# Prologue rebalanced across engines, and the transposed-mask stores moved to the GpSimd queue

A Trainium2 kernel in raw Bass, reviewed for correctness before it was run.

## The reference

~~~python
import numpy as np
import jax
import jax.numpy as jnp
def _softmax(x, axis=-1):
    return jax.nn.softmax(x, axis=axis)
def _gelu(x):
    return jax.nn.gelu(x, approximate=True)
def _silu(x):
    return jax.nn.silu(x)
def _sigmoid(x):
    return jax.nn.sigmoid(x)
def _layernorm(x, axis=-1, eps=1e-05):
    m = jnp.mean(x, axis=axis, keepdims=True)
    v = jnp.var(x, axis=axis, keepdims=True)
    return (x - m) / jnp.sqrt(v + eps)
def _scatter_add(tgt, idx, src, axis=0):
    return tgt.at[idx].add(src)
def _segment_sum(src, seg, n):
    return jax.ops.segment_sum(src, seg, n)
kernel_name = 'mk_adj_preln_d2_adj_r2_659172'
def setup_inputs(seed: int=0):
    np.random.seed(seed)
    _w = jnp.asarray
    def _rec_inputs():
        import jax
        import jax.numpy as jnp
        _gk = jax.random.key(seed)
        x = -0.0005207 + 1.001 * jax.random.normal(jax.random.fold_in(_gk, 1), (8192, 128), jnp.float32)
        _a = jax.random.bernoulli(jax.random.fold_in(_gk, 2), 0.00195312, (8192, 8192))
        _a = jnp.logical_or(_a, jnp.swapaxes(_a, -1, -2))
        _a = jnp.logical_or(_a, jnp.eye(8192, dtype=bool))
        _af = _a.astype(jnp.float32)
        adj = _af
        return (x, adj)
    x, adj = _rec_inputs()
    def _L0_gnn_setup():
        import jax, jax.numpy as jnp
        import numpy as np
        N = 4096
        D = 128
        ALPHA = 0.2
        NEG_INF = -9000000000000000.0
        key = jax.random.key(seed)
        k1, k2, k3, k4, k5, k6 = jax.random.split(key, 6)
        inputs = jax.random.normal(k1, (N, D), dtype=jnp.float32)
        adj = (jax.random.uniform(k2, (N, N)) < 32.0 / N).astype(jnp.float32)
        adj = jnp.maximum(adj, jnp.eye(N, dtype=jnp.float32))
        cmt_weight = jax.random.uniform(k3, (N, 1), dtype=jnp.float32)
        W = jax.random.normal(k4, (D, D), dtype=jnp.float32) * (1.0 / np.sqrt(D))
        a1 = jax.random.normal(k5, (D, 1), dtype=jnp.float32) * 0.1
        a2 = jax.random.normal(k6, (D, 1), dtype=jnp.float32) * 0.1
        return {'inputs': inputs, 'adj': adj, 'cmt_weight': cmt_weight, 'W': W, 'a1': a1, 'a2': a2}
    _L0_gnn_all = _L0_gnn_setup()
    _L0_gnn_in = {k: v for k, v in _L0_gnn_all.items() if k in ('cmt_weight', 'W', 'a1', 'a2')}
    del _L0_gnn_all
    def _L1_gnn_setup():
        import jax, jax.numpy as jnp
        import numpy as np
        N = 10000
        D = 128
        F = 128
        K = F // 8
        key = jax.random.key(seed)
        k1, k2, k3, k4, k5 = jax.random.split(key, 5)
        h = jax.random.normal(k1, (N, D), dtype=jnp.float32)
        adj = jax.random.uniform(k2, (N, N), dtype=jnp.float32)
        W1 = jax.random.normal(k3, (D, K), dtype=jnp.float32) * 0.05
        W2 = jax.random.normal(k4, (K, D, F), dtype=jnp.float32) * 0.05
        b = jax.random.normal(k5, (K, F), dtype=jnp.float32) * 0.05
        return {'h': h, 'adj': adj, 'W1': W1, 'W2': W2, 'b': b}
    _L1_gnn_all = _L1_gnn_setup()
    _L1_gnn_in = {k: v for k, v in _L1_gnn_all.items() if k in ('W1', 'W2', 'b')}
    del _L1_gnn_all
    return {'x': x, 'adj': adj, 'L0_gnn_cmt_weight': _L0_gnn_in['cmt_weight'], 'L0_gnn_W': _L0_gnn_in['W'], 'L0_gnn_a1': _L0_gnn_in['a1'], 'L0_gnn_a2': _L0_gnn_in['a2'], 'L1_gnn_W1': _L1_gnn_in['W1'], 'L1_gnn_W2': _L1_gnn_in['W2'], 'L1_gnn_b': _L1_gnn_in['b']}
def reference(x, adj, L0_gnn_cmt_weight, L0_gnn_W, L0_gnn_a1, L0_gnn_a2, L1_gnn_W1, L1_gnn_W2, L1_gnn_b):
    import jax
    import jax.numpy as jnp
    def _L0_gnn_ref(inputs, adj, cmt_weight, W, a1, a2):
        import jax, jax.numpy as jnp
        import numpy as np
        N = 4096
        D = 128
        ALPHA = 0.2
        NEG_INF = -9000000000000000.0
        Wh = inputs @ W
        f1 = Wh @ a1
        f2 = Wh @ a2
        e = jax.nn.leaky_relu(f1 + f2.T, negative_slope=ALPHA)
        scores = jnp.where(adj > 0, e, NEG_INF)
        att = jax.nn.softmax(scores, axis=-1)
        node_out = jax.nn.relu(att @ Wh)
        return node_out
    def _L1_gnn_ref(h, adj, W1, W2, b):
        import jax, jax.numpy as jnp
        import numpy as np
        N = 10000
        D = 128
        F = 128
        K = F // 8
        node = h @ W1
        hw = jnp.einsum('nc,kcf->nkf', h, W2)
        x = jnp.einsum('nk,nkf->nf', node, hw)
        x = adj @ x
        x = x + node @ b
        return jax.nn.relu(x)
    h = jnp.maximum(_layernorm(x, axis=-1), 0.0)
    x = x + _L0_gnn_ref(h, adj, L0_gnn_cmt_weight, L0_gnn_W, L0_gnn_a1, L0_gnn_a2)
    h = jnp.maximum(_layernorm(x, axis=-1), 0.0)
    x = x + _L1_gnn_ref(h, adj, L1_gnn_W1, L1_gnn_W2, L1_gnn_b)
    return x
_drawn_inputs = setup_inputs
def setup_inputs(seed=0):
    import zlib
    import numpy as np
    out = dict(_drawn_inputs(seed))
    spreads = {}
    factors = {'L0_gnn_a1': 6.427, 'L1_gnn_b': 6.357}
    for name, (base, spread) in spreads.items():
        noise = np.random.default_rng([zlib.crc32(name.encode()), seed]).standard_normal(out[name].shape)
        drawn = base * np.exp(spread * noise) if base else spread * noise
        out[name] = jnp.asarray(drawn.astype(out[name].dtype))
    for name, factor in factors.items():
        out[name] = (out[name] * factor).astype(out[name].dtype)
    return out
~~~

## The kernel before

This version passed the check below.

Parts that the change does not touch are left out, as marked.

~~~python
from contextlib import ExitStack
import concourse.bass as bass
from concourse import mybir
FP32 = mybir.dt.float32
BF16 = mybir.dt.bfloat16
FP32R = mybir.dt.float32r
U8 = mybir.dt.uint8
U16 = mybir.dt.uint16
ALU = mybir.AluOpType
ACT = mybir.ActivationFunctionType
AX = mybir.AxisListType
EPS = 1e-5
SLOPE = 0.2
EDGE = 64.0
def build(nc, x, adj, W, a1, a2, W1, W2, b, out):
    N, D = x.shape
    K = W1.shape[1]
    P = 128
    T = 8
    BLK = P * T
    NB = N // BLK
    NT = NB * T
    C = T // 2
    HB = 512
    IT = NB // 2
    HT = T // 2
    assert NB == T and BLK == 2 * HB and D == P
    SQ = 32
    A = P // SQ
    COLS = BLK // A
    GR = SQ * T
# ... lines 32 to 37 left out
    zrow_d = nc.dram_tensor("zrow_d", [NT, P], FP32).ap()
    maskT_d = nc.dram_tensor("maskT_d", [NB, NB, P, C * BLK], U16).ap()
    msg_d = nc.dram_tensor("msg_d", [P, NT, 2 * D], FP32R).ap()
    keep_d = nc.dram_tensor("keep_d", [P, NT, 2 * D], FP32).ap()
    credit_d = nc.dram_tensor("credit_d", [2, P], FP32).ap()
    ctx = ExitStack()
    with ctx:
        def sb(name, shape, dt=FP32):
            return ctx.enter_context(nc.sbuf_tensor(name, shape, dt))
        def bank(name):
            return ctx.enter_context(nc.psum_tensor(name, [P, HB], FP32))
        def sem(name):
            return ctx.enter_context(nc.semaphore(name))
# ... lines 51 to 115 left out
        ut_flat = ut[:, :, :].rearrange("p t f -> p (t f)")
        def rows_of(i):
            if i == 0:
                return xt[:, :, :]
# ... lines 120 to 124 left out
        def rows_of_pair(i):
            if i < 6:
                return spare[:, i - 2:i, :]
            return prod[:, :, :].rearrange("p (h t) f -> p h (t f)", h=2)
        def block_of(step):
            return (step + 1) % NB
        stat8 = p_sb[:, 3, 0:NT * 6].rearrange("p (t s) -> p t s", s=6)
# ... lines 132 to 150 left out
        ROW = D + 1
        GROUPS = [(0, 3), (3, 6), (6, 8)]
        NODE = h_ps[:, D:D + K]
        BIAS = h_ps[:, D + K:D + K + D]
# ... lines 155 to 227 left out
        PERIOD = 7
        ORDER = (5, 0, 1, 2, 3, 4, 6, 7)
# ... lines 230 to 236 left out
        first_act = act_count(True, NT, 0)
        def ends_block(jg):
            return isinstance(jg, int) and jg == IT - 1
        def attention_loop(eng, turn, start_block=None, end_block=None, alone=False, loads=False):
            def one_block(ib, finish, last):
                if start_block:
# ... lines 243 to 259 left out
            one_block(NB - 1, True, True)
        def load_quadrants(eng, ib, jg, c, quadrants):
            for a in quadrants:
                eng.dma_start(adj_sb[a * SQ:(a + 1) * SQ, c, :].rearrange("r (t n) -> r t n", n=2 * COLS),
                              adj_v[bass.ds(group(ib, c), 1), :, :, bass.ds(jg * 2 * BLK + a * 2 * COLS, 2 * COLS)]
                              .rearrange("g r t n -> (g r) t n")).then_inc(adj_in[c], 16)
        def load_x(eng, i, quadrants):
            for c in quadrants:
                eng.dma_start(rows_of(i)[c * SQ:(c + 1) * SQ, :, :], x_v[group(i, c)]).then_inc(x_in[i], 16)
        def load_x_pair(eng, i, quadrants):
            for c in quadrants:
                eng.dma_start(rows_of_pair(i)[c * SQ:(c + 1) * SQ, :, :],
                              x_v[group(i, c):group(i, c) + 2].rearrange("h r t f -> r h (t f)")).then_inc(x_in[i], 16)
        def load_xt(eng, pb):
            eng.wait_ge(mv_done, T * pb + 1)
            for c in range(A):
                eng.dma_start(xt[c * SQ:(c + 1) * SQ, :, :], x_v[bass.ds(group(pb, c), 1)]
                              .rearrange("g r t f -> (g r) t f")).then_inc(xt_in, 16)
        @block.sync
        def _(sp):
            sp.sem_inc(xt_in, 16 * A)
            load_x(sp, 1, (0, 1))
            for i in range(2, NB, 2):
                load_x_pair(sp, i, (0, 1))
            load_x(sp, 0, (0, 1))
            for c in range(A):
                load_quadrants(sp, 0, 0, c, (0, 1))
            def turn(i, ib, jg, rows=False):
                for c in range(A):
                    if isinstance(i, int) and i == 1:
                        sp.wait_ge(adj_cast[0][c], 1)
                    sp.wait_ge(adj_cast[1][c], i)
                    load_quadrants(sp, ib, jg, c, (0, 1))
                    if rows and c == 2:
                        load_xt(sp, ib - 1)
# ... lines 295 to 303 left out
            for c in range(A):
                sp.wait_ge(adj_cast[1][c], NB * IT)
            for p in range(2):
                sp.wait_ge(mt_stored[p], 16 * 2 * IT)
            def load_messages(s):
                o = ORDER[s]
# ... lines 310 to 326 left out
            def load_kept(ii):
                sp.wait_ge(out_ready, ii * 4 + 4)
                sp.dma_start(keeps[:, :, :], keep_d[:, bass.ds(2 * T * ii, 2 * T), :]).then_inc(keeps_in, 16)
            for s in range(4):
                load_masks(0, s)
            sp.wait_ge(squared, A * NB * NB)
            sp.wait_ge(kept, (ORDER[0] + 1) * T + 2)
            load_messages(0)
            for p in range(2):
                sp.wait_ge(mt_stored[p], 16 * NB * IT)
            for r in range(4):
                sp.wait_ge(p_used[r], 4 * NB * IT)
# ... lines 339 to 350 left out
        def _(pool):
            pool.sem_inc(prod_read, 1)
            pool.sem_inc(kept, 1)
            pool.memset(zeros16[:, :], 0.0).then_inc(consts, 1)
            pool.memset(eps[:, :], EPS).then_inc(consts, 1)
            pool.dma_start(w_sb[:, :], W).then_inc(par_in, 16)
            pool.dma_start(a12[:, 0:1], a1).then_inc(par_in, 16)
            pool.dma_start(a12[:, 1:2], a2).then_inc(par_in, 16)
            pool.memset(ident[:, :], 0.0).then_inc(consts, 1)
            pool.wait_ge(consts, 3)
            pool.affine_select(out=ident[:, :], in_=ident[:, :], compare_op=ALU.not_equal, fill=1.0, base=0,
                               pattern=[[-1, P]], channel_multiplier=1).then_inc(consts, 1)
            pool.memset(ones[:, :], 1.0).then_inc(consts, 1)
            pool.dma_start(b_sb[:, :], b).then_inc(par1_in, 16)
            pool.dma_start(wcat[:, K * D:K * D + K], W1).then_inc(par1_in, 16)
            pool.wait_ge(consts, 5)
            for r, stored in enumerate((msg_out[1], keep_out[1])):
                pool.dma_start(credit_d[r:r + 1, :], ones[0:1, :]).then_inc(stored, 16)
            def norm(i):
                pool.wait_ge(rstd8_done, i + 1)
                if i >= 2:
                    pool.wait_ge(xnT_done, 2 * (i - 1))
                for t in range(HT, T):
                    n = T * i + t
                    ins = pool.tensor_scalar(xn8[:, i % 2, t, :], rows_of(block_of(i))[:, t, :], mv8[:, n, 0:1], rstd8[:, n:n + 1],
                                             ALU.subtract, ALU.mult)
                ins.then_inc(xn8_pool, 1)
            norm(0)
            pool.wait_ge(setup_act, 2)
            pool.tensor_scalar(f1rep, ones[:, :], wa[:, 0:1], None, ALU.mult).then_inc(f1rep_done, 1)
            for i in range(1, NB):
                norm(i)
            pool.wait_ge(setup_dve, 12)
            pool.tensor_scalar(zcol[:, :], fcol[:, :, 0], gmm[:, 0:1], shifts[:, 2:3], ALU.add, ALU.min)\
                .then_inc(zcol_done, 1)
            pool.wait_ge(zcol_done, 1)
            pool.wait_ge(setup_act, 4)
            pool.tensor_copy(whx[:, :, D], bcol[:, :]).then_inc(b_set, 1)
            for stored in (msg_out[1], keep_out[1]):
                pool.wait_ge(stored, 16)
# ... lines 391 to 402 left out
            def finish_tile(p, u, m):
# ... lines 404 to 411 left out
                pool.wait_ge(cut_step, 2 * m + 1)
                pool.tensor_tensor(low, msg32[:, :], high.bitcast(FP32), ALU.subtract).then_inc(cut_step, 1)
                pool.wait_ge(cut_step, 2 * m + 2)
                pool.sem_inc(past_pool, 1)
                pool.dma_start(msg_d[:, bass.ds(m, 1), :].bitcast(FP32), msg[:, p:p + 1, :].bitcast(FP32))\
                    .then_inc(msg_out[p], 16)
                pool.wait_ge(node_copied, 2 * m + 3)
                pool.wait_ge(xn_done, m + 1)
                pool.sem_inc(past_pool, 1)
                pool.dma_start(keep_d[:, bass.ds(m, 1), :], keep[:, p:p + 1, :]).then_inc(keep_out[p], 16)
            def load_z(ib):
                pool.dma_start(zbf[:, bass.ds((ib % 2) * BLK, BLK)],
                               zrow_d[bass.ds(ib * T, T), :].rearrange("t p -> (t p)").partition_broadcast(P))\
                    .then_inc(zb_in, 16)
            pool.wait_ge(z_stored, 16)
            def start_block(ib, last):
                if not last:
                    if not (isinstance(ib, int) and ib == 0):
                        pool.wait_ge(zb_in, 16 * ib)
                    pool.wait_ge(p_ready, T * NB * ib)
                    load_z(ib + 1)
            def finish_block(ib):
                with pool.Fori(0, IT) as jg:
                    for p in range(2):
                        u = ib * IT + jg
                        finish_tile(p, u, 2 * u + p)
            start_block(0, False)
            with pool.Fori(0, NB - 2) as before:
                start_block(before + 1, False)
                finish_block(before)
            finish_block(NB - 2)
            for r in range(4):
                pool.wait_ge(p_used[r], 4 * NB * IT)
            for p in range(2):
                pool.wait_ge(mt_stored[p], 16 * NB * IT)
            pool.wait_ge(squared, A * NB * NB)
            for mi in range(T):
                u, p, m = (NB - 1) * IT + mi // 2, mi % 2, (NB - 1) * T + mi
# ... lines 450 to 459 left out
                pool.wait_ge(cut_step, 2 * m + 1)
                pool.tensor_tensor(msgs[:, m, 1, :], msg32[:, :], msgs[:, m, 0, :].bitcast(FP32), ALU.subtract)\
                    .then_inc(cut_step, 1)
                pool.wait_ge(node_copied, 2 * m + 3)
                pool.wait_ge(xn_done, m + 1)
                pool.dma_start(keep_d[:, m:m + 1, :], keep[:, p:p + 1, :]).then_inc(keep_out[p], 16)
            pool.wait_ge(keep_out[1], 16 * (IT * NB + 1))
            pool.sem_inc(kept, 1)
        @block.scalar
        def _(act):
            load_x(act, 1, (2, 3))
            for i in range(2, 6, 2):
                load_x_pair(act, i, (2, 3))
            act.sem_inc(node_copied, 1)
            act.sem_inc(hw_scaled[0], 1)
            act.sem_inc(hw_scaled[1], 1)
            act.wait_ge(consts, 2)
            act.activation(std[:, :], eps[:, :], ACT.Sqrt)
            load_x_pair(act, 6, (2, 3))
            load_x(act, 0, (2, 3))
            load_quadrants(act, 0, 0, 0, (2, 3))
            act.sem_inc(out_stored, 128)
            def deviation(i):
                act.wait_ge(mv8_done, i + 1)
                act.activation(std8[:, T * i:T * (i + 1)], mv8[:, T * i:T * (i + 1), 1], ACT.Sqrt, bias=eps[:, :])\
                   .then_inc(std8_done, 1)
            def relu_x(i, halves=(0, 1)):
                for g in halves:
                    act.wait_ge(xnT_done, 2 * i + g + 1)
                    if i >= 2:
                        act.wait_ge(wh_done, 3 * (i - 2) + 2 + g)
                    act.activation(hT4[:, i % 2, g, :], mt_ps[g][:, :], ACT.Relu,
                                   accum_out=hsum[:, 2 * i + g:2 * i + g + 1]).then_inc(hT_done, 1)
            def take_wh(i):
                for g, (t0, t1) in enumerate(GROUPS):
                    act.wait_ge(wh_done, 3 * i + g + 1)
                    row = T * block_of(i)
                    act.activation(whx[:, row + t0:row + t1, :].rearrange("p t f -> p (t f)"),
                                   ot_ps[g][:, 0:(t1 - t0) * (D + 2)], ACT.Copy).then_inc(wh_copied, 1)
            def load_upper(i, c):
                if isinstance(i, int) and i >= NB * IT:
                    return
                if isinstance(i, int) and i == 1:
                    act.wait_ge(adj_cast[0][c], 1)
                act.wait_ge(adj_cast[1][c], i)
                load_quadrants(act, i // IT, i % IT, c, (2, 3))
            def cast(c, h, count, squared_before):
                act.wait_ge(adj_in[c], 16 * A * count)
                act.wait_ge(squared, squared_before)
                act.activation(m8[:, h, c, :].rearrange("p (t n) -> p t n", n=COLS), adj_halves[:, c, :, h, :],
                               ACT.Copy, scale=EDGE).then_inc(adj_cast[h][c], 1)
            deviation(0)
            load_quadrants(act, 0, 0, 1, (2, 3))
            act.wait_ge(setup_pe, 1)
            act.activation(tr_sb[:, :], u_ps[:, 0:D], ACT.Copy).then_inc(setup_act, 1)
            act.wait_ge(setup_pe, 2)
            act.activation(wa[:, :], h_ps[:, 0:2], ACT.Copy).then_inc(setup_act, 1)
            relu_x(0, (0,))
            deviation(1)
            relu_x(0, (1,))
            for i in range(NB):
                if i + 2 < NB:
                    deviation(i + 2)
                if i + 1 < NB:
                    relu_x(i + 1)
                take_wh(i)
                if i < 2:
                    load_quadrants(act, 0, 0, 2 + i, (2, 3))
            act.wait_ge(setup_pe, 3)
            act.activation(w1T, mt_ps[1][0:K, 0:D], ACT.Copy).then_inc(setup_act, 1)
            cast(3, 0, 1, 0)
            act.activation(std[:, :], eps[:, :], ACT.Exp)
            act.wait_ge(setup_dve, 12)
            act.activation(bcol[:, :], fcol[:, :, 1], ACT.Exp, bias=shifts[:, 0:1]).then_inc(setup_act, 1)
            act.activation(qcol[:, :], fcol[:, :, 1], ACT.Exp, bias=shifts[:, 1:2], scale=SLOPE - 1.0)\
               .then_inc(setup_act, 1)
            for h in range(2):
                act.wait_ge(zrow_done, h + 1)
                act.activation(zbf[:, h * HB:(h + 1) * HB], zrow[:, h * HB:(h + 1) * HB], ACT.Exp, scale=1.0 - SLOPE)\
                   .then_inc(z0_copied, 1)
            act.wait_ge(zcol_done, 1)
            act.activation(zcol[:, :], zcol[:, :], ACT.Exp, scale=1.0 - SLOPE).then_inc(setup_act, 1)
            for c in range(A):
                if c >= 2:
                    cast(c, 1, 1, 0)
                if c < 3:
                    load_upper(1, c)
            act.activation(std[:, :], eps[:, :], ACT.Sqrt)
            act.wait_ge(setup_pe, 7)
            act.activation(wcat[:, K * D + K:], mt_ps[1][:, D:2 * D], ACT.Copy).then_inc(setup_act, 1)
            act.wait_ge(setup_pe, 8)
            act.activation(whsum[:, :], mt_ps[1][:, 2 * D:3 * D], ACT.Copy).then_inc(setup_act, 1)
            act.activation(zT[:, :], h_ps[0:NT, D:D + P], ACT.Copy).then_inc(setup_act, 1)
            act.wait_ge(setup_act, 9)
            act.dma_start(zrow_d, zT[:, :]).then_inc(z_stored, 16)
            def relu_h(m):
                act.wait_ge(hps_done, m + 2)
                act.activation(hT[:, :], h_ps[:, 0:D], ACT.Relu).then_inc(h_done, 1)
            def finish_tile(k, p, u, m, t, pb, cast_ahead=None, relu_done=False):
                if k == 1:
                    act.wait_ge(mv_done, m + 2)
                    act.activation(std[:, :], mv[:, 1:2], ACT.Sqrt, bias=eps[:, :]).then_inc(std_done, 1)
                if k == 2:
                    if cast_ahead:
                        cast_ahead()
                if k == 2:
                    if not relu_done:
                        relu_h(m)
                    act.wait_ge(node_done, m + 1)
                    act.activation(node[:, :], NODE, ACT.Copy).then_inc(node_copied, 1)
                    act.wait_ge(kept, m + 1)
                    act.activation(keep[:, p, D:2 * D], BIAS, ACT.Copy).then_inc(node_copied, 1)
                    act.wait_ge(node_copied, 2 * m + 3)
                    act.wait_ge(prod_read, m + 1)
                if k >= 2:
                    for g in ((0, 1) if k == 2 else (2, 3)):
                        act.wait_ge(hw_done, 4 * m + g + 1)
                        for j in range(4):
                            head = 4 * g + j
                            ins = act.activation(prod[:, head, :], hw_ps[g % 2][:, j * D:(j + 1) * D], ACT.Copy,
                                                 scale=node[:, head:head + 1])
                        ins.then_inc(hw_scaled[g % 2], 1)
            def copy_sums(ib):
                if not (isinstance(ib, int) and ib == 0):
                    act.wait_ge(u_read, T * ib)
                    act.wait_ge(den_read, ib)
                for h, (t0, t1) in enumerate(GROUPS):
# ... lines 587 to 590 left out
                    act.activation(ut[:, t0:t1, :].rearrange("p t f -> p (t f)"),
                                   ot_ps[h][:, 0:(t1 - t0) * ROW], ACT.Copy).then_inc(ot_copied, 1)
            def convert(ii, first, t):
                s, r = t // T, t % 2
                for ib in range(2):
                    if not on_dve(first, t, ib):
                        act.wait_ge(masks_in[s % 4], 16 * (ii * (NB // 4) + s // 4 + 1))
                        if not (first and t < 2):
                            act.wait_ge(conv_used[r][ib], ii * (NT // 2) + t // 2)
                        act.activation(mask32[:, r, ib, :], masks[:, s % 4, ib, t % T // 4, :, t % 4], ACT.Copy)\
                           .then_inc(conv_act, 1)
            def turn(i, ib, jg, finish, last):
                for p in range(2):
                    n = 2 * i + p
                    ends = ends_block(jg) and p == 1
                    sums_wait = ends and not finish
                    for k in range(C):
                        if k == 1:
                            load_upper(i + 1 + p, 3 - 2 * p)
                        if k == 3 and not sums_wait:
                            load_upper(i + 2, 2 * p)
                        if k == 0:
                            act.wait_ge(squared, A * n + A)
                            act.dma_start(maskT_d[bass.ds(2 * jg + p, 1), bass.ds(ib, 1), :, :]
                                          .rearrange("s i p w -> (s i p) w"),
                                          mt[:, p, :, :].rearrange("p c n -> p (c n)")).then_inc(mt_stored[p], 16)
                        if ends and last and k == 2:
                            load_xt(act, ib)
                        if ends and k == 3:
                            if last:
                                convert(0, True, 0)
                            copy_sums(ib)
                            if sums_wait:
                                load_upper(i + 2, 2 * p)
                        ahead = None if last else lambda: cast(2 * p + 1, 0, i + 2, 2 * A * i + 2 * p + 2)
                        if finish:
                            u = i - IT
                            finish_tile(k, p, u, 2 * u + p, 2 * jg + p, ib - 1, ahead)
                        elif k == 2 and ahead:
                            ahead()
                        if k < 2 and not last:
                            cast(2 * p, k, i + 2, A * (2 * i + k) + 2 * p + 1)
                        if k == (3 if sums_wait else 2) and not last:
                            cast(2 * p + 1, 1, i + 2, A * (2 * i + 1) + 2 * p + 2)
            attention_loop(act, turn, loads=True)
# ... lines 636 to 676 left out
        def _(pe):
# ... lines 678 to 682 left out
                              start=True, stop=True)
            pe.wait_ge(consts, 1)
            idle_run(16, hw_ps[0])
            pe.wait_ge(consts, 4)
            pe.wait_ge(par_in, 48)
            pe.transpose(u_ps[:, 0:D], w_sb[:, :], ident[:, :]).then_inc(setup_pe, 1)
            pe.wait_ge(setup_act, 1)
            pe.matmul(h_ps[:, 0:2], tr_sb[:, :], a12[:, :], start=True, stop=True).then_inc(setup_pe, 1)
            def turn_x(i, g):
                pe.wait_ge(xn8_pool if g else xn8_done, i + 1)
                if i:
                    pe.wait_ge(hT_done, 2 * (i - 1) + g + 1)
                for j in range(4):
                    ins = pe.transpose(mt_ps[g][:, j * D:(j + 1) * D], xn8[:, i % 2, 4 * g + j, :], ident[:, :])
                ins.then_inc(xnT_done, 1)
            def project(i):
                for g, (t0, t1) in enumerate(GROUPS):
                    if i:
                        pe.wait_ge(wh_copied, 3 * (i - 1) + g + 1)
                    for t in range(t0, t1):
                        pe.wait_ge(hT_done, 2 * i + t // 4 + 1)
                        ins = pe.matmul(ot_ps[g][:, (t - t0) * (D + 2):(t - t0 + 1) * (D + 2)],
                                        hT4[:, i % 2, t // 4, t % 4 * P:(t % 4 + 1) * P], wx_sb[:, :], start=True, stop=True)
                        if t == t1 - 1:
                            ins.then_inc(wh_done, 1)
            for g in range(2):
                turn_x(0, g)
            pe.wait_ge(setup_act, 2)
            idle_run(4, h_ps)
            for i in range(NB):
                if i + 1 < NB:
                    for g in range(2):
                        turn_x(i + 1, g)
                project(i)
                if i < NB - 1:
                    idle_run(4, h_ps)
            pe.wait_ge(f1rep_done, 1)
            for g in range(2):
                pe.matmul(hw_ps[g][:, :], f1rep, hT4[:, (NB - 1) % 2, g, :], start=True, stop=True).then_inc(f1_done, 1)
            pe.wait_ge(hT_done, 2 * NB)
            pe.wait_ge(par1_in, 32)
            pe.transpose(mt_ps[1][0:K, 0:D], wcat[:, K * D:K * D + K], ident[:, :]).then_inc(setup_pe, 1)
            pe.wait_ge(setup_dve, 4)
            pe.transpose(h_ps[0:2, 0:P], ext[:, :], ident[:, :]).then_inc(setup_pe, 1)
            idle_run(2, mt_ps[0])
            pe.wait_ge(setup_dve, 8)
            pe.matmul(h_ps[:, HB // 2:HB // 2 + 2], ones[0:2, :], extd[:, :], start=True, stop=True)\
              .then_inc(setup_pe, 1)
            pe.wait_ge(setup_act, 3)
            pe.matmul(mt_ps[1][:, 2 * D:3 * D], hrep[:, :], w_sb[:, :], start=True, stop=True).then_inc(setup_pe, 1)
            pe.matmul(mt_ps[1][:, D:2 * D], w1T, b_sb[:, :], start=True, stop=True).then_inc(setup_pe, 1)
            idle_run(6, mt_ps[0])
            pe.wait_ge(setup_act, 6)
            pe.transpose(h_ps[0:NT, D:D + P], zcol[:, :], ident[:, :]).then_inc(setup_pe, 1)
            def finish_tile(k, m, pb):
                if k == 2:
                    pe.wait_ge(h_done, m + 1)
                    pe.matmul(h_ps[:, D:D + K + D], hT[:, :], wcat[:, K * D:], start=True, stop=True)\
                      .then_inc(node_done, 1)
                if k >= 2:
                    for g in ((0, 1) if k == 2 else (2, 3)):
                        pe.wait_ge(hw_scaled[g % 2], 2 * m + g // 2 + 1)
                        pe.matmul(hw_ps[g % 2][:, :], hT[:, :], wcat[:, g * HB:(g + 1) * HB], start=True, stop=True)\
                          .then_inc(hw_done, 1)
            def finish_turn_h(m):
                pe.wait_ge(xn_done, m + 1)
                pe.wait_ge(node_copied, 2 * m + 1)
                pe.transpose(h_ps[:, 0:D], xn[:, :], ident[:, :]).then_inc(hps_done, 1)
            def half_turn(ib, jg, p, finish, last):
                i = ib * IT + jg
                n = 2 * i + p
# ... lines 754 to 757 left out
                for k in range(C):
                    for b_ in range(2):
# ... lines 760 to 764 left out
                        for h, (t0, t1) in enumerate(GROUPS):
# ... lines 766 to 772 left out
                            if end and h < 2:
                                ins.then_inc(ot_done, 1)
                        ins.then_inc(p_used[r], 1)
                        if finish and k == 2 and b_ == 0:
                            finish_turn_h(m)
# ... lines 778 to 791 left out
            def turn_result(ii):
# ... lines 793 to 795 left out
                for g in range(4):
                    for j in range(4):
                        ins = pe.transpose(y_ps[g][:, j * P:(j + 1) * P],
                                           yT[:, (4 * g + j) * P:(4 * g + j + 1) * P], ident[:, :])
                    ins.then_inc(y_turned, 1)
            def gather(ii, first):
                for t in range(NT):
# ... lines 803 to 807 left out
                    for ib in range(2):
# ... lines 809 to 822 left out
                        for c in range(2):
                            for h in range(2):
                                ins = pe.matmul(acc_ps[2 * ib + h][:, :], msgs[:, ORDER[s] * T + t % T, c, :],
                                                mask32[:, r, ib, h * HB:(h + 1) * HB],
                                                start=t == 0 and c == 0, stop=t == NT - 1 and c == 1)
                        ins.then_inc(conv_used[r][ib], 1)
                    mi, at = t // PERIOD, t % PERIOD
                    if first and mi < T:
# ... lines 831 to 839 left out
            gather(0, True)
            with pe.Fori(1, NB // 2) as ii:
                gather(ii, False)
            turn_result(NB // 2 - 1)
        @block.vector
        def _(dve):
            dve.sem_inc(mv_done, 1)
            dve.sem_inc(out_ready, 4)
            def statistics(i):
                bk = block_of(i)
                dve.wait_ge(x_in[bk if bk < 2 else bk // 2 * 2], 16 * A)
                for n in range(T * i, T * (i + 1)):
                    ins = dve.bn_stats(stat8[:, n, :], rows_of(block_of(i))[:, n - T * i, :])
                ins.then_inc(stats8, 1)
                dve.wait_ge(stats8, i + 1)
                for n in range(T * i, T * (i + 1)):
                    ins = dve.bn_aggr(mv8[:, n, :], stat8[:, n, :])
                ins.then_inc(mv8_done, 1)
            def norm(i):
                dve.wait_ge(std8_done, i + 1)
                dve.reciprocal(rstd8[:, T * i:T * (i + 1)], std8[:, T * i:T * (i + 1)]).then_inc(rstd8_done, 1)
                dve.wait_ge(rstd8_done, i + 1)
                if i >= 2:
                    dve.wait_ge(xnT_done, 2 * (i - 1))
                for t in range(HT):
                    n = T * i + t
                    ins = dve.tensor_scalar(xn8[:, i % 2, t, :], rows_of(block_of(i))[:, t, :], mv8[:, n, 0:1], rstd8[:, n:n + 1],
                                            ALU.subtract, ALU.mult)
                ins.then_inc(xn8_done, 1)
            for i in range(2):
                statistics(i)
                norm(i)
            statistics(2)
            for i in range(2, NB):
                if i + 1 < NB:
                    statistics(i + 1)
                norm(i)
            def turn_squares(p, c):
                dve.transpose(mt_squares[:, p, c, :, :, :], m8_squares[:, p, c, :, :, :]).then_inc(squared, 1)
            def first_squares(c):
                dve.wait_ge(adj_cast[0][c], 1)
                turn_squares(0, c)
            def first_cast(c, h):
                dve.wait_ge(adj_in[c], 16 * A)
                dve.tensor_scalar(m8[:, h, c, :].rearrange("p (t n) -> p t n", n=COLS), adj_halves[:, c, :, h, :],
                                  EDGE, None, ALU.mult).then_inc(adj_cast[h][c], 1)
            for c in range(3):
                first_cast(c, 0)
                first_squares(c)
                if c < 2:
                    first_cast(c, 1)
            dve.wait_ge(wh_copied, 3 * NB)
            dve.sem_inc(setup_dve, 1)
            dve.tensor_reduce(ext[:, 0:1], fcol[:, :, 1], AX.X, ALU.max).then_inc(setup_dve, 1)
            dve.tensor_reduce(ext[:, 1:2], fcol[:, :, 1], AX.X, ALU.min).then_inc(setup_dve, 1)
            dve.wait_ge(setup_dve, 3)
            dve.tensor_scalar(ext[:, 1:2], ext[:, 1:2], -1.0, None, ALU.mult).then_inc(setup_dve, 1)
            dve.tensor_reduce(hsum1[:, :], hsum[:, :], AX.X, ALU.add).then_inc(setup_dve, 1)
            dve.wait_ge(setup_dve, 5)
            dve.tensor_scalar(hrep[:, :], ones[:, :], hsum1[:, :], None, ALU.mult).then_inc(setup_dve, 1)
            dve.wait_ge(setup_pe, 4)
            dve.tensor_reduce(ext2[:, :], h_ps[0:2, 0:P], AX.X, ALU.max).then_inc(setup_dve, 1)
            dve.wait_ge(setup_dve, 7)
            dve.tensor_scalar(extd[:, :], ident[0:2, 0:2], ext2[:, 0:1], None, ALU.mult).then_inc(setup_dve, 1)
            first_squares(3)
            dve.wait_ge(setup_pe, 5)
            dve.tensor_copy(gmm[:, :], h_ps[:, HB // 2:HB // 2 + 2]).then_inc(setup_dve, 1)
            dve.wait_ge(setup_dve, 9)
            dve.tensor_scalar(shifts[:, 0:1], gmm[:, 0:1], -1.0, None, ALU.mult).then_inc(setup_dve, 1)
            dve.tensor_scalar(shifts[:, 1:2], gmm[:, 0:1], 1.0 - SLOPE, None, ALU.mult).then_inc(setup_dve, 1)
            dve.tensor_tensor(shifts[:, 2:3], gmm[:, 0:1], gmm[:, 1:2], ALU.add).then_inc(setup_dve, 1)
            dve.wait_ge(setup_dve, 12)
# ... lines 912 to 915 left out
            def scale_rows(n):
                rows = wh[:, bass.ds(n * T, T), :]
                dve.tensor_tensor(rows, rows, bcol[:, bass.ds(n * T, T)].unsqueeze(2).to_broadcast([P, T, D]),
                                  ALU.mult).then_inc(wh_scaled, 1)
            dve.wait_ge(setup_act, 4)
            scale_rows(0)
            def finish_tile(k, p, u, m, t, pb):
                x1 = keep[:, p, 0:D]
                if k == 0:
                    dve.wait_ge(den_read, pb + 1)
                    dve.scalar_tensor_tensor(att[:, :], whsum[:, :], empty[:, bass.ds(t, 1)],
                                             ut[:, bass.ds(t, 1), 0:D].rearrange("p t f -> p (t f)"),
                                             ALU.mult, ALU.add).then_inc(u_read, 1)
                elif k == 1:
                    dve.wait_ge(u_read, m + 1)
# ... lines 931 to 942 left out
                elif k == 2:
                    dve.wait_ge(std_done, m + 1)
                    dve.reciprocal(rstd[:, :], std[:, :]).then_inc(rstd_done, 1)
                    dve.wait_ge(rstd_done, m + 1)
                    dve.wait_ge(hps_done, m + 1)
                    dve.tensor_scalar(xn[:, :], x1, mv[:, 0:1], rstd[:, :], ALU.subtract, ALU.mult)\
                       .then_inc(xn_done, 1)
            def weigh(n, i, ib, p, k, b_, tile):
                r = 2 * (k % 2) + b_
                dve.wait_ge(p_used[r], 4 * i + 2 * p + k // 2)
                dve.scalar_tensor_tensor(p_sb[:, r, :], zbf[:, bass.ds((ib % 2) * BLK, BLK)],
                                         qcol[:, bass.ds(tile + b_, 1)], mtb[:, p, k // 2, :, 2 * (k % 2) + b_],
                                         ALU.max, ALU.mult).then_inc(p_ready, 1)
            def turn(i, ib, jg, finish, last):
                for p in range(2):
                    n = 2 * i + p
                    u = i - IT
                    for k in range(C):
                        tile = (2 * jg + p) * T + 2 * k
                        if k == 0:
                            dve.wait_ge(squared, A * n + A)
                        weighed = p == 0 and k < 2 and isinstance(jg, int) and jg == 0
                        if not weighed:
# ... lines 966 to 972 left out
                        if not (last and p == 1):
                            dve.wait_ge(adj_cast[1 - p][k], i + 1 + p)
                            if k == 0 and not (isinstance(i, int) and i == 0 and p == 0):
                                dve.sem_inc(past_dve, 1)
                                dve.wait_ge(mt_stored[1 - p], 16 * (i + p))
                            turn_squares(1 - p, k)
            def start_weights(ib):
                if isinstance(ib, int) and ib == 0:
                    dve.wait_ge(z0_copied, 2)
                else:
                    dve.wait_ge(zb_in, 16 * ib)
                dve.wait_ge(squared, A * (NB * ib + 1))
                for k in range(2):
                    for b_ in range(2):
# ... lines 987 to 996 left out
            def end_block(ib):
# ... lines 998 to 1002 left out
                dve.wait_ge(ot_copied, 3 * ib + 3)
                dve.tensor_scalar(empty[:, :], ut[:, :, D], 0.0, None, ALU.is_equal).then_inc(den_step, 1)
                dve.wait_ge(den_step, 2 * ib + 1)
                dve.scalar_tensor_tensor(den[:, :], empty[:, :], float(N), ut[:, :, D], ALU.mult, ALU.add)\
# ... lines 1007 to 1055 left out
_INS = ["x", "adj", "L0_gnn_W", "L0_gnn_a1", "L0_gnn_a2", "L1_gnn_W1", "L1_gnn_W2", "L1_gnn_b"]
def kernel(**inputs):
# ... lines 1058 to 1062 left out
    for name in _INS:
        a = _np.ascontiguousarray(inputs[name])
        arrays[f"in_{name}_dram"] = a
        args.append(nc.dram_tensor(f"in_{name}_dram", a.shape, mybir.dt.from_np(a.dtype), kind="ExternalInput").ap())
    shape = inputs["x"].shape
    args.append(nc.dram_tensor("out_0_dram", shape, FP32, kind="ExternalOutput").ap())
# ... lines 1069 to 1072 left out
~~~

## The change

The change shortens the setup phase and takes work off ScalarE in the attention loop. Blocks 1 to 3 of `x` load singly so that statistics can start sooner, VectorE normalizes all of the last block, and the `W1` transpose and the Exp table load move into the projection loop. The first casts of the upper mask half all go to ScalarE. The stores of `mt` to `maskT_d` leave ScalarE for GpSimd, which issues block 0 in a loop of its own and each later block just ahead of the finishing work on the previous one.

~~~diff
--- before.py
+++ after.py
@@ -277,10 +277,11 @@
                               .rearrange("g r t f -> (g r) t f")).then_inc(xt_in, 16)
         @block.sync
         def _(sp):
             sp.sem_inc(xt_in, 16 * A)
-            load_x(sp, 1, (0, 1))
-            for i in range(2, NB, 2):
+            for i in range(1, 4):
+                load_x(sp, i, (0, 1))
+            for i in range(4, NB, 2):
                 load_x_pair(sp, i, (0, 1))
             load_x(sp, 0, (0, 1))
             for c in range(A):
                 load_quadrants(sp, 0, 0, c, (0, 1))
@@ -377,9 +378,9 @@
                 ins.then_inc(xn8_pool, 1)
             norm(0)
             pool.wait_ge(setup_act, 2)
             pool.tensor_scalar(f1rep, ones[:, :], wa[:, 0:1], None, ALU.mult).then_inc(f1rep_done, 1)
-            for i in range(1, NB):
+            for i in range(1, NB - 1):
                 norm(i)
             pool.wait_ge(setup_dve, 12)
             pool.tensor_scalar(zcol[:, :], fcol[:, :, 0], gmm[:, 0:1], shifts[:, 2:3], ALU.add, ALU.min)\
                 .then_inc(zcol_done, 1)
@@ -422,20 +423,29 @@
             def load_z(ib):
                 pool.dma_start(zbf[:, bass.ds((ib % 2) * BLK, BLK)],
                                zrow_d[bass.ds(ib * T, T), :].rearrange("t p -> (t p)").partition_broadcast(P))\
                     .then_inc(zb_in, 16)
-            pool.wait_ge(z_stored, 16)
             def start_block(ib, last):
                 if not last:
                     if not (isinstance(ib, int) and ib == 0):
                         pool.wait_ge(zb_in, 16 * ib)
                     pool.wait_ge(p_ready, T * NB * ib)
                     load_z(ib + 1)
+            def store_mask(ib, jg, p):
+                pool.wait_ge(squared, A * (NB * ib + 2 * jg + p) + A)
+                pool.sem_inc(past_pool, 1)
+                pool.dma_start(maskT_d[bass.ds(2 * jg + p, 1), bass.ds(ib, 1), :, :].rearrange("s i p w -> (s i p) w"),
+                               mt[:, p, :, :].rearrange("p c n -> p (c n)")).then_inc(mt_stored[p], 16)
             def finish_block(ib):
                 with pool.Fori(0, IT) as jg:
                     for p in range(2):
                         u = ib * IT + jg
+                        store_mask(ib + 1, jg, p)
                         finish_tile(p, u, 2 * u + p)
+            with pool.Fori(0, IT) as jg:
+                for p in range(2):
+                    store_mask(0, jg, p)
+            pool.wait_ge(z_stored, 16)
             start_block(0, False)
             with pool.Fori(0, NB - 2) as before:
                 start_block(before + 1, False)
                 finish_block(before)
@@ -466,19 +476,18 @@
             pool.wait_ge(keep_out[1], 16 * (IT * NB + 1))
             pool.sem_inc(kept, 1)
         @block.scalar
         def _(act):
-            load_x(act, 1, (2, 3))
-            for i in range(2, 6, 2):
-                load_x_pair(act, i, (2, 3))
+            for i in range(1, 4):
+                load_x(act, i, (2, 3))
+            load_x_pair(act, 4, (2, 3))
             act.sem_inc(node_copied, 1)
             act.sem_inc(hw_scaled[0], 1)
             act.sem_inc(hw_scaled[1], 1)
             act.wait_ge(consts, 2)
             act.activation(std[:, :], eps[:, :], ACT.Sqrt)
             load_x_pair(act, 6, (2, 3))
             load_x(act, 0, (2, 3))
-            load_quadrants(act, 0, 0, 0, (2, 3))
             act.sem_inc(out_stored, 128)
             def deviation(i):
                 act.wait_ge(mv8_done, i + 1)
                 act.activation(std8[:, T * i:T * (i + 1)], mv8[:, T * i:T * (i + 1), 1], ACT.Sqrt, bias=eps[:, :])\
@@ -508,9 +517,10 @@
                 act.wait_ge(squared, squared_before)
                 act.activation(m8[:, h, c, :].rearrange("p (t n) -> p t n", n=COLS), adj_halves[:, c, :, h, :],
                                ACT.Copy, scale=EDGE).then_inc(adj_cast[h][c], 1)
             deviation(0)
-            load_quadrants(act, 0, 0, 1, (2, 3))
+            for c in range(2):
+                load_quadrants(act, 0, 0, c, (2, 3))
             act.wait_ge(setup_pe, 1)
             act.activation(tr_sb[:, :], u_ps[:, 0:D], ACT.Copy).then_inc(setup_act, 1)
             act.wait_ge(setup_pe, 2)
             act.activation(wa[:, :], h_ps[:, 0:2], ACT.Copy).then_inc(setup_act, 1)
@@ -524,12 +534,14 @@
                     relu_x(i + 1)
                 take_wh(i)
                 if i < 2:
                     load_quadrants(act, 0, 0, 2 + i, (2, 3))
-            act.wait_ge(setup_pe, 3)
-            act.activation(w1T, mt_ps[1][0:K, 0:D], ACT.Copy).then_inc(setup_act, 1)
+                if i == 2:
+                    act.wait_ge(setup_pe, 3)
+                    act.activation(w1T, hw_ps[1][0:K, 0:D], ACT.Copy).then_inc(setup_act, 1)
+                if i == NB - 2:
+                    act.activation(std[:, :], eps[:, :], ACT.Exp)
             cast(3, 0, 1, 0)
-            act.activation(std[:, :], eps[:, :], ACT.Exp)
             act.wait_ge(setup_dve, 12)
             act.activation(bcol[:, :], fcol[:, :, 1], ACT.Exp, bias=shifts[:, 0:1]).then_inc(setup_act, 1)
             act.activation(qcol[:, :], fcol[:, :, 1], ACT.Exp, bias=shifts[:, 1:2], scale=SLOPE - 1.0)\
                .then_inc(setup_act, 1)
@@ -539,10 +551,9 @@
                    .then_inc(z0_copied, 1)
             act.wait_ge(zcol_done, 1)
             act.activation(zcol[:, :], zcol[:, :], ACT.Exp, scale=1.0 - SLOPE).then_inc(setup_act, 1)
             for c in range(A):
-                if c >= 2:
-                    cast(c, 1, 1, 0)
+                cast(c, 1, 1, 0)
                 if c < 3:
                     load_upper(1, c)
             act.activation(std[:, :], eps[:, :], ACT.Sqrt)
             act.wait_ge(setup_pe, 7)
@@ -608,13 +619,8 @@
                         if k == 1:
                             load_upper(i + 1 + p, 3 - 2 * p)
                         if k == 3 and not sums_wait:
                             load_upper(i + 2, 2 * p)
-                        if k == 0:
-                            act.wait_ge(squared, A * n + A)
-                            act.dma_start(maskT_d[bass.ds(2 * jg + p, 1), bass.ds(ib, 1), :, :]
-                                          .rearrange("s i p w -> (s i p) w"),
-                                          mt[:, p, :, :].rearrange("p c n -> p (c n)")).then_inc(mt_stored[p], 16)
                         if ends and last and k == 2:
                             load_xt(act, ib)
                         if ends and k == 3:
                             if last:
@@ -688,9 +694,12 @@
             pe.transpose(u_ps[:, 0:D], w_sb[:, :], ident[:, :]).then_inc(setup_pe, 1)
             pe.wait_ge(setup_act, 1)
             pe.matmul(h_ps[:, 0:2], tr_sb[:, :], a12[:, :], start=True, stop=True).then_inc(setup_pe, 1)
             def turn_x(i, g):
-                pe.wait_ge(xn8_pool if g else xn8_done, i + 1)
+                if i == NB - 1:
+                    pe.wait_ge(xn8_done, i + 1 + g)
+                else:
+                    pe.wait_ge(xn8_pool if g else xn8_done, i + 1)
                 if i:
                     pe.wait_ge(hT_done, 2 * (i - 1) + g + 1)
                 for j in range(4):
                     ins = pe.transpose(mt_ps[g][:, j * D:(j + 1) * D], xn8[:, i % 2, 4 * g + j, :], ident[:, :])
@@ -713,23 +722,23 @@
                 if i + 1 < NB:
                     for g in range(2):
                         turn_x(i + 1, g)
                 project(i)
-                if i < NB - 1:
+                if i == 1:
+                    pe.wait_ge(par1_in, 32)
+                    pe.transpose(hw_ps[1][0:K, 0:D], wcat[:, K * D:K * D + K], ident[:, :]).then_inc(setup_pe, 1)
+                if i < NB - 2:
                     idle_run(4, h_ps)
             pe.wait_ge(f1rep_done, 1)
+            pe.wait_ge(setup_act, 3)
             for g in range(2):
                 pe.matmul(hw_ps[g][:, :], f1rep, hT4[:, (NB - 1) % 2, g, :], start=True, stop=True).then_inc(f1_done, 1)
-            pe.wait_ge(hT_done, 2 * NB)
-            pe.wait_ge(par1_in, 32)
-            pe.transpose(mt_ps[1][0:K, 0:D], wcat[:, K * D:K * D + K], ident[:, :]).then_inc(setup_pe, 1)
             pe.wait_ge(setup_dve, 4)
             pe.transpose(h_ps[0:2, 0:P], ext[:, :], ident[:, :]).then_inc(setup_pe, 1)
             idle_run(2, mt_ps[0])
             pe.wait_ge(setup_dve, 8)
             pe.matmul(h_ps[:, HB // 2:HB // 2 + 2], ones[0:2, :], extd[:, :], start=True, stop=True)\
               .then_inc(setup_pe, 1)
-            pe.wait_ge(setup_act, 3)
             pe.matmul(mt_ps[1][:, 2 * D:3 * D], hrep[:, :], w_sb[:, :], start=True, stop=True).then_inc(setup_pe, 1)
             pe.matmul(mt_ps[1][:, D:2 * D], w1T, b_sb[:, :], start=True, stop=True).then_inc(setup_pe, 1)
             idle_run(6, mt_ps[0])
             pe.wait_ge(setup_act, 6)
@@ -846,9 +855,9 @@
             dve.sem_inc(mv_done, 1)
             dve.sem_inc(out_ready, 4)
             def statistics(i):
                 bk = block_of(i)
-                dve.wait_ge(x_in[bk if bk < 2 else bk // 2 * 2], 16 * A)
+                dve.wait_ge(x_in[bk if bk < 4 else bk // 2 * 2], 16 * A)
                 for n in range(T * i, T * (i + 1)):
                     ins = dve.bn_stats(stat8[:, n, :], rows_of(block_of(i))[:, n - T * i, :])
                 ins.then_inc(stats8, 1)
                 dve.wait_ge(stats8, i + 1)
@@ -860,13 +869,14 @@
                 dve.reciprocal(rstd8[:, T * i:T * (i + 1)], std8[:, T * i:T * (i + 1)]).then_inc(rstd8_done, 1)
                 dve.wait_ge(rstd8_done, i + 1)
                 if i >= 2:
                     dve.wait_ge(xnT_done, 2 * (i - 1))
-                for t in range(HT):
-                    n = T * i + t
-                    ins = dve.tensor_scalar(xn8[:, i % 2, t, :], rows_of(block_of(i))[:, t, :], mv8[:, n, 0:1], rstd8[:, n:n + 1],
-                                            ALU.subtract, ALU.mult)
-                ins.then_inc(xn8_done, 1)
+                for g in range(2 if i == NB - 1 else 1):
+                    for t in range(HT * g, HT * g + HT):
+                        n = T * i + t
+                        ins = dve.tensor_scalar(xn8[:, i % 2, t, :], rows_of(block_of(i))[:, t, :], mv8[:, n, 0:1], rstd8[:, n:n + 1],
+                                                ALU.subtract, ALU.mult)
+                    ins.then_inc(xn8_done, 1)
             for i in range(2):
                 statistics(i)
                 norm(i)
             statistics(2)
@@ -878,17 +888,15 @@
                 dve.transpose(mt_squares[:, p, c, :, :, :], m8_squares[:, p, c, :, :, :]).then_inc(squared, 1)
             def first_squares(c):
                 dve.wait_ge(adj_cast[0][c], 1)
                 turn_squares(0, c)
-            def first_cast(c, h):
+            def first_cast(c):
                 dve.wait_ge(adj_in[c], 16 * A)
-                dve.tensor_scalar(m8[:, h, c, :].rearrange("p (t n) -> p t n", n=COLS), adj_halves[:, c, :, h, :],
-                                  EDGE, None, ALU.mult).then_inc(adj_cast[h][c], 1)
+                dve.tensor_scalar(m8[:, 0, c, :].rearrange("p (t n) -> p t n", n=COLS), adj_halves[:, c, :, 0, :],
+                                  EDGE, None, ALU.mult).then_inc(adj_cast[0][c], 1)
             for c in range(3):
-                first_cast(c, 0)
+                first_cast(c)
                 first_squares(c)
-                if c < 2:
-                    first_cast(c, 1)
             dve.wait_ge(wh_copied, 3 * NB)
             dve.sem_inc(setup_dve, 1)
             dve.tensor_reduce(ext[:, 0:1], fcol[:, :, 1], AX.X, ALU.max).then_inc(setup_dve, 1)
             dve.tensor_reduce(ext[:, 1:2], fcol[:, :, 1], AX.X, ALU.min).then_inc(setup_dve, 1)
~~~

## The check

The check is the build for the chip, then a run in the instruction-level simulator with its race detector on. The run must end, and the outputs must be finite and agree with the reference within bounds. The ways it can end:

A. it passes
B. a data race: two accesses to the same memory (SBUF, PSUM or DRAM) that nothing orders, a PSUM bank conflict among them
C. a semaphore race: a wait that different increments can meet, or an increment or clear that is not ordered with a wait and can change what the wait sees
D. deadlock or hang: instructions wait on each other for ever, whether the build finds the cycle, the simulator stops, or the run times out
E. NaN or inf turns up in an output or on the way
F. wrong values: finite, but they differ from the reference by more than the check allows
G. a read of memory that was never written or still holds another tile's data, or an access out of bounds
H. the build refuses the kernel: no space, an operand or instruction that the hardware rules do not allow, or a check of the builder such as low-precision accumulation
I. the chip stops the program with an error

## The review, before the run

Constants: NB=T=8, IT=4, A=4, so 64 half turns n=2i+p.

**Mask stores (most rearranged).**
- Count: the new loop stores block 0, and `store_mask(ib + 1, jg, p)` in `finish_block` runs for ib=0..6. That is 64 stores, 32 per `mt_stored[p]`, or 512. This matches the `16 * NB * IT` waits on SP and GpSimd. SP's `16 * 2 * IT`=128 still means blocks 0 and 1.
- Data ready: `A * (NB * ib + 2 * jg + p) + A` is 4n+4, the value ScalarE used.
- Reuse of `mt`: VectorE waits `mt_stored[1 - p] >= 16 * (i + p)`. At (4,1) that is 80, the fifth p=0 store, `store_mask(1,0,0)`. The next store on a semaphore needs squares that wait for the previous store, so no two stores on one semaphore overlap.
- Cycle check: store n now sits behind the finish of half n-1. VectorE's squares in half n+1 need store n. That finish needs only `xn_done`, `node_copied`, the scaled products and similar results of half n-1, which are already behind VectorE. Squares for n run in half n-1, from casts ScalarE made in turn i-1. No cycle.
- `load_z(1)` now waits for store n=7, hence `squared`=32, reached at (3,0). `start_weights(1)` needs `zb_in`=16 after that. `start_block(1)` needs `p_ready`=64, all from block 0. No cycle.
- Dropping ScalarE's `squared` wait: each `cast` names its own exact count, for example 8i+1 for h=0, c=0. In the last half turn, the waits on `mv_done` and `node_done` come after VectorE's final squares.

**Last block's norm.** `xn8_done` reaches 7 after i=6, then 8 and 9. PE waits `i + 1 + g`, giving 8 and 9. `xn8_pool` is needed only up to 7, and GpSimd supplies 7. Slot 1 of `xn8` is guarded by `xnT_done >= 12`, which covers both halves of step 5, GpSimd's old writes included.

**x loads.** `x_in[1..3]`, `[4]`, `[6]` and `[0]` each get 32 from SP and 32 from ScalarE, 64 = `16 * A`. Steps 0..7 read blocks 1..7,0 and pick the right semaphore. `x_in[3]` must exist. Its definition is not shown.

**First casts.** ScalarE supplies `adj_cast[1][c]`=1 for all four c before `load_upper(1, c)`. VectorE supplies `adj_cast[0][0..2]` and ScalarE c=3. Both counts are waited on before `adj_sb` is reloaded. Each `adj_in[c]` still gets 64.

**W1 transpose in `hw_ps[1]`.**
- `setup_pe` 3 now comes after `project(1)`, gated by `par1_in` 32. ScalarE waits for it after `take_wh(2)`, which needs later PE work, so it cannot block.
- The f1 matmul that overwrites the bank waits `setup_act` 3. The order of `setup_pe` and `setup_act` increments is unchanged, so later thresholds keep their meaning.
- The dropped `hT_done` 16 wait is already made by `project(7)` for t≥4. It still protects `mt_ps[1]`.

**Table load.** `ACT.Exp` into `std` at i=6 follows `deviation(7)` at i=5. `std` is not read during setup.

**Build rules.** `mt` and `maskT_d` went through a ScalarE DMA before, so no cast arises. DMAs at register offsets already run on GpSimd. `past_pool` gains increments, and no shown code waits on it.

**Numerics.** The arithmetic is the same. Multiplying by 64 is exact on either engine.

**Least trust:** `w1T`. It is written without a slice, like `f1rep`, so it is probably a view of another buffer, and it is now written at step 2 instead of after the f1 matmuls. If it overlaps `f1rep` or `xn8`, the early write would collide. No shown line puts it there, and idle finish-phase buffers are as natural a home.

A 0.83, B 0.05, C 0.02, D 0.04, E 0.005, F 0.025, G 0.01, H 0.015, I 0.005

Forecast: A

## The result

The version passed the check. It also gave the right result on a Trainium2 chip.

## Which parts matter

Each of these was run through the same check:

- the change without its part at lines 426 to 438 (from `pool.wait_ge(z_stored, 16)`) of the kernel before: deadlocked ("DeadlockException: Deadlock detected! / simulate(): machine quiescent with 17 timeline(s) still parked — deadlock: /   core 0 I-104: parked on SemWait { wait: SyncWait { sync_type: semaphore, id: 142, ant_name: Some("adj_cast10"), wait_mode: sem_ge_imm, wait_value: Some(3), wait_reg: None }, receive_overhead_ns: 0 }")
- the change without its part at lines 528 to 616 (from `act.wait_ge(setup_pe, 3)`) of the kernel before: deadlocked ("DeadlockException: Deadlock detected! / simulate(): machine quiescent with 49 timeline(s) still parked — deadlock: /   core 0 I-1319: parked on SemWait { wait: SyncWait { sync_type: semaphore, id: 142, ant_name: Some("adj_cast10"), wait_mode: sem_ge_imm, wait_value: Some(1), wait_reg: None }, receive_overhead_ns: 4 }")
- the change without its part at lines 692 to 731 (from `pe.wait_ge(xn8_pool if g else xn8_done, i + 1)`) of the kernel before: deadlocked ("DeadlockException: Deadlock detected! / simulate(): machine quiescent with 8 timeline(s) still parked — deadlock: /   core 0 I-1243: parked on SemWait { wait: SyncWait { sync_type: semaphore, id: 112, ant_name: Some("setup_pe"), wait_mode: sem_ge_imm, wait_value: Some(3), wait_reg: None }, receive_overhead_ns: 8 }")

## Why

The change moves work between engines, so each wait must still meet its increments. The pass and three leave-out runs support the counts below.

**Mask stores.** `store_mask` is the only issuer of the mask stores once ScalarE's copy is gone. Its `pool.wait_ge(squared, A * (NB * ib + 2 * jg + p) + A)` orders the store after VectorE's four transposes of that half. VectorE's `dve.wait_ge(mt_stored[1 - p], 16 * (i + p))` orders the next overwrite after the store. Block 0's loop gives 8 stores and `finish_block` gives 7 × 8, which is 64 in all, or 512 per semaphore. That is the total the tail waits name.

The run without the GpSimd part shows what these stores hold up. `mt_stored` never rises, so VectorE stops at i=0, p=1, k=0, where it needs 16. By then `squared` is at most 8: four first squares and four from half 0. ScalarE's cast of `m8[:, 0, 0, :]` at i=1, k=0 needs 9, so it stops there. The third increment of `adj_cast[1][0]` comes later in ScalarE's queue, and the printed wait is for 3 on `adj_cast10`. By the printed lines that waiter is SP's `sp.wait_ge(adj_cast[1][c], i)`.

Order inside GpSimd matters too. Block 0's stores stand before `start_block(before + 1, False)`, whose first trip waits for `p_ready` 64. Placed after it, they would wait for weights that VectorE cannot make until they have run (not run).

**First upper casts.** VectorE's `first_cast(c, 1)` is removed for c=0 and 1, and ScalarE's `cast(c, 1, 1, 0)` now runs for all four. Without the ScalarE part, nobody makes the first cast for c=0. ScalarE reaches `load_upper(1, c)` at c=0 and waits for `adj_cast[1][0]` to be 1. The next increment stands later in its own queue. SP waits on the same value. The message shows that wait but does not say which engine it is on.

**W1 transpose.** ScalarE now waits `setup_pe` 3 at i=2 of its projection loop, so PE must raise it early. PE does so after `project(1)`, while ScalarE's wait follows `take_wh(2)`, which needs `project(2)`. Without the PE part, the third increment stands after the whole loop. PE gets through `project(3)` and stops at `turn_x(5, 0)`, which needs `xn8_done` 6. VectorE needs `std8_done` 6, and `deviation(5)` stands behind ScalarE's wait. That closes the cycle, with the printed wait `setup_pe` 3.

In the full version, `pe.wait_ge(setup_act, 3)` before the f1 matmuls keeps `hw_ps[1]` intact until `w1T` is copied. `project(7)` already waits for `wh_copied` increments that follow that copy in ScalarE's queue, so it is not shown that the f1 matmuls would overtake the copy without this wait (not run).

**Last block's norm.** GpSimd stops at `xn8_pool` 7, and VectorE raises `xn8_done` to 8 and 9. PE's `i + 1 + g` asks for exactly those. Waiting for 8 on both halves would let the second transpose read early (not run). `xnT_done` 12 frees both halves of slot 1.

**Not settled by the shown lines.** The storage behind `w1T` is left out, so the clean check and the chip run, not the printed code, speak for its earlier write. The split of the `x` loads and the moved Exp had no leave-out run of their own.

## On a chip

The version also gave the right result on a Trainium2 chip, so correctness there rests on that run. Speed stays open: the Trainium skill's page "SBUF — State Buffer" says that a DMA issued from GpSimd can wait for descriptors while VectorE holds the shared port pair. No timing is shown for the stores moved to that queue.

## The review in hindsight

The forecast was right. The deciding step was the store count together with the cycle check: 64 stores, `squared` = 4n+4, and VectorE's `mt_stored` wait needing store n no earlier than half n+1. The first leave-out run stops where those counts say it must once the stores are missing.

The review also paired the removed VectorE casts with the added ScalarE ones, and placed PE's `setup_pe` 3 before ScalarE's wait for it. The other two runs stop at the waits those pairings satisfy.

One small gap: it traced `start_block` only for blocks 0 and 1. Later trips have the same order, with `p_ready` 64·ib standing before the first store of block ib. By the shown lines, that store's squares and the weights waited for need no mask store but earlier ones, so the conclusion holds, but the step was not written out.

Its least-trusted place, `w1T`, proved harmless. That doubt came from a definition that is left out.

## What to carry to other kernels

When work moves from one engine's queue to another's, check the giver and the taker as a pair: the increments on each semaphore must still meet every wait on it, and each must come early enough in its new queue. Here the runs without the parts that hold the new issuer of the mask stores, the new maker of the first upper casts, or the earlier `setup_pe` increment each deadlocked. The printed wait can be far from the missing step: a missing mask store showed up as a wait on a cast. So follow the counts back through each engine's code order.
